# Dense stage: input tile double-buffered by step parity, with one load semaphore per slot

A Trainium2 kernel in raw Bass, reviewed for correctness before it was run.

## The reference

~~~python
import numpy as np
import jax
import jax.numpy as jnp
def _softmax(x, axis=-1):
    return jax.nn.softmax(x, axis=axis)
def _gelu(x):
    return jax.nn.gelu(x, approximate=True)
def _silu(x):
    return jax.nn.silu(x)
def _sigmoid(x):
    return jax.nn.sigmoid(x)
def _layernorm(x, axis=-1, eps=1e-05):
    m = jnp.mean(x, axis=axis, keepdims=True)
    v = jnp.var(x, axis=axis, keepdims=True)
    return (x - m) / jnp.sqrt(v + eps)
def _scatter_add(tgt, idx, src, axis=0):
    return tgt.at[idx].add(src)
def _segment_sum(src, seg, n):
    return jax.ops.segment_sum(src, seg, n)
kernel_name = 'mk_gnn_resnorm_d4_gnn_r64_f66bf6'
def setup_inputs(seed: int=0):
    np.random.seed(seed)
    _w = jnp.asarray
    def _rec_inputs():
        import jax
        import jax.numpy as jnp
        _gk = jax.random.key(seed)
        x = 0.0007147 + 1 * jax.random.normal(jax.random.fold_in(_gk, 1), (100000, 64), jnp.float32)
        src = jax.random.randint(jax.random.fold_in(_gk, 2), (25000,), 0, 100000, jnp.int32)
        dst = jax.random.randint(jax.random.fold_in(_gk, 3), (25000,), 0, 100000, jnp.int32)
        _o = jnp.argsort(dst, stable=True)
        src = src[_o]
        dst = dst[_o]
        edge_attr_3 = 0.00117183 + 1.0004 * jax.random.normal(jax.random.fold_in(_gk, 12), (25000, 3), jnp.float32)
        return (x, src, dst, edge_attr_3)
    x, src, dst, edge_attr_3 = _rec_inputs()
    def _L0_gnn_setup():
        import jax, jax.numpy as jnp
        import numpy as np
        M = 50000
        E = 12500
        C_IN = 64
        C_OUT = 64
        DIM = 3
        RADIUS = 1.0
        EPS = 1e-05
        def layer_norm(x, g, b):
            mu = jnp.mean(x, axis=-1, keepdims=True)
            var = jnp.mean((x - mu) ** 2, axis=-1, keepdims=True)
            return (x - mu) * jax.lax.rsqrt(var + EPS) * g + b
        key = jax.random.key(seed)
        ks = jax.random.split(key, 12)
        inv = 1.0 / np.sqrt(C_OUT)
        return {'source': jax.random.randint(ks[0], (E,), 0, M), 'target': jax.random.randint(ks[1], (E,), 0, M), 'features': jax.random.normal(ks[2], (M, C_IN), dtype=jnp.float32), 'hood_coords': jax.random.normal(ks[3], (E, DIM), dtype=jnp.float32), 'Wd1': jax.random.normal(ks[4], (DIM, C_OUT), dtype=jnp.float32) / np.sqrt(DIM), 'bd1': jnp.zeros((C_OUT,), jnp.float32), 'g1': jnp.ones((C_OUT,), jnp.float32), 'b1': jnp.zeros((C_OUT,), jnp.float32), 'Wd2': jax.random.normal(ks[5], (C_OUT, C_OUT), dtype=jnp.float32) * inv, 'bd2': jnp.zeros((C_OUT,), jnp.float32), 'g2': jnp.ones((C_OUT,), jnp.float32), 'b2': jnp.zeros((C_OUT,), jnp.float32), 'W1': jax.random.normal(ks[6], (C_IN, C_OUT), dtype=jnp.float32) / np.sqrt(C_IN), 'W2': jax.random.normal(ks[7], (C_IN, C_OUT), dtype=jnp.float32) / np.sqrt(C_IN), 'W3': jax.random.normal(ks[8], (C_IN, C_OUT), dtype=jnp.float32) / np.sqrt(C_IN)}
    _L0_gnn_all = _L0_gnn_setup()
    _L0_gnn_in = {k: v for k, v in _L0_gnn_all.items() if k in ('Wd1', 'bd1', 'g1', 'b1', 'Wd2', 'bd2', 'g2', 'b2', 'W1', 'W2', 'W3')}
    del _L0_gnn_all
    def _L1_gnn_setup():
        import jax, jax.numpy as jnp
        import numpy as np
        N_NODES = 100000
        N_EDGES = 15625
        D = 64
        BN_EPS = 1e-05
        L2_EPS = 1e-12
        key = jax.random.key(seed)
        ks = jax.random.split(key, 7)
        scale = 1.0 / np.sqrt(D)
        x = jax.random.normal(ks[0], (N_NODES, D), dtype=jnp.float32)
        edge_index = jax.random.randint(ks[1], (2, N_EDGES), 0, N_NODES, dtype=jnp.int64)
        W_l = jax.random.normal(ks[2], (D, D), dtype=jnp.float32) * scale
        W_r = jax.random.normal(ks[3], (D, D), dtype=jnp.float32) * scale
        b = jnp.zeros((D,), dtype=jnp.float32)
        gamma = jnp.ones((D,), dtype=jnp.float32)
        beta = jnp.zeros((D,), dtype=jnp.float32)
        return {'x': x, 'W_l': W_l, 'W_r': W_r, 'b': b, 'gamma': gamma, 'beta': beta, 'edge_index': edge_index}
    _L1_gnn_all = _L1_gnn_setup()
    _L1_gnn_in = {k: v for k, v in _L1_gnn_all.items() if k in ('W_l', 'W_r', 'b', 'gamma', 'beta')}
    del _L1_gnn_all
    def _L2_gnn_setup():
        import jax, jax.numpy as jnp
        import numpy as np
        N_NODES = 100000
        N_EDGES = 25000
        INPUT_DIM = 64
        H_DIM = 1
        key = jax.random.key(seed)
        k_h, k_src, k_dst, k_w, k_b = jax.random.split(key, 5)
        h = jax.random.normal(k_h, (N_NODES, INPUT_DIM), dtype=jnp.float32)
        src = jax.random.randint(k_src, (N_EDGES,), 0, N_NODES, dtype=jnp.int32)
        dst = jax.random.randint(k_dst, (N_EDGES,), 0, N_NODES, dtype=jnp.int32)
        W = jax.random.normal(k_w, (H_DIM, 2 * INPUT_DIM), dtype=jnp.float32) * 0.1
        b = jax.random.normal(k_b, (H_DIM,), dtype=jnp.float32) * 0.1
        return {'h': h, 'src': src, 'dst': dst, 'W': W, 'b': b}
    _L2_gnn_all = _L2_gnn_setup()
    _L2_gnn_in = {k: v for k, v in _L2_gnn_all.items() if k in ('W', 'b')}
    del _L2_gnn_all
    def _L3_gnn_setup():
        import jax, jax.numpy as jnp
        import numpy as np
        N_NODES = 100000
        N_EDGES = 25000
        N_FEATS = 64
        HID1 = 128
        HID2 = 128
        def _gcn_conv(x, src, dst, norm, W, b, n_nodes):
            h = x @ W.T
            msg = h[src] * norm[:, None]
            out = jax.ops.segment_sum(msg, dst, num_segments=n_nodes)
            return out + b
        key = jax.random.key(seed)
        ks = jax.random.split(key, 8)
        x = jax.random.normal(ks[0], (N_NODES, N_FEATS), dtype=jnp.float32)
        edge_index = jax.random.randint(ks[1], (2, N_EDGES), 0, N_NODES, dtype=jnp.int64)
        W1 = jax.random.normal(ks[2], (HID1, N_FEATS), dtype=jnp.float32) * (1.0 / np.sqrt(N_FEATS))
        b1 = jnp.zeros((HID1,), dtype=jnp.float32)
        W2 = jax.random.normal(ks[3], (HID2, HID1), dtype=jnp.float32) * (1.0 / np.sqrt(HID1))
        b2 = jnp.zeros((HID2,), dtype=jnp.float32)
        W3 = jax.random.normal(ks[4], (N_FEATS, HID2), dtype=jnp.float32) * (1.0 / np.sqrt(HID2))
        b3 = jnp.zeros((N_FEATS,), dtype=jnp.float32)
        return {'x': x, 'edge_index': edge_index, 'W1': W1, 'b1': b1, 'W2': W2, 'b2': b2, 'W3': W3, 'b3': b3}
    _L3_gnn_all = _L3_gnn_setup()
    _L3_gnn_in = {k: v for k, v in _L3_gnn_all.items() if k in ('W1', 'b1', 'W2', 'b2', 'W3', 'b3')}
    del _L3_gnn_all
    return {'x': x, 'src': src, 'dst': dst, 'edge_attr_3': edge_attr_3, 'L0_gnn_Wd1': _L0_gnn_in['Wd1'], 'L0_gnn_bd1': _L0_gnn_in['bd1'], 'L0_gnn_g1': _L0_gnn_in['g1'], 'L0_gnn_b1': _L0_gnn_in['b1'], 'L0_gnn_Wd2': _L0_gnn_in['Wd2'], 'L0_gnn_bd2': _L0_gnn_in['bd2'], 'L0_gnn_g2': _L0_gnn_in['g2'], 'L0_gnn_b2': _L0_gnn_in['b2'], 'L0_gnn_W1': _L0_gnn_in['W1'], 'L0_gnn_W2': _L0_gnn_in['W2'], 'L0_gnn_W3': _L0_gnn_in['W3'], 'L1_gnn_W_l': _L1_gnn_in['W_l'], 'L1_gnn_W_r': _L1_gnn_in['W_r'], 'L1_gnn_b': _L1_gnn_in['b'], 'L1_gnn_gamma': _L1_gnn_in['gamma'], 'L1_gnn_beta': _L1_gnn_in['beta'], 'L2_gnn_W': _L2_gnn_in['W'], 'L2_gnn_b': _L2_gnn_in['b'], 'L3_gnn_W1': _L3_gnn_in['W1'], 'L3_gnn_b1': _L3_gnn_in['b1'], 'L3_gnn_W2': _L3_gnn_in['W2'], 'L3_gnn_b2': _L3_gnn_in['b2'], 'L3_gnn_W3': _L3_gnn_in['W3'], 'L3_gnn_b3': _L3_gnn_in['b3']}
def reference(x, src, dst, edge_attr_3, L0_gnn_Wd1, L0_gnn_bd1, L0_gnn_g1, L0_gnn_b1, L0_gnn_Wd2, L0_gnn_bd2, L0_gnn_g2, L0_gnn_b2, L0_gnn_W1, L0_gnn_W2, L0_gnn_W3, L1_gnn_W_l, L1_gnn_W_r, L1_gnn_b, L1_gnn_gamma, L1_gnn_beta, L2_gnn_W, L2_gnn_b, L3_gnn_W1, L3_gnn_b1, L3_gnn_W2, L3_gnn_b2, L3_gnn_W3, L3_gnn_b3):
    import jax
    import jax.numpy as jnp
    def _L0_gnn_ref(source, target, features, hood_coords, Wd1, bd1, g1, b1, Wd2, bd2, g2, b2, W1, W2, W3):
        import jax, jax.numpy as jnp
        import numpy as np
        M = 50000
        E = 12500
        C_IN = 64
        C_OUT = 64
        DIM = 3
        RADIUS = 1.0
        EPS = 1e-05
        def layer_norm(x, g, b):
            mu = jnp.mean(x, axis=-1, keepdims=True)
            var = jnp.mean((x - mu) ** 2, axis=-1, keepdims=True)
            return (x - mu) * jax.lax.rsqrt(var + EPS) * g + b
        m = features.shape[0]
        x = hood_coords / RADIUS
        d = jax.nn.gelu(layer_norm(x @ Wd1 + bd1, g1, b1), approximate=False)
        d = jax.nn.gelu(layer_norm(d @ Wd2 + bd2, g2, b2), approximate=False)
        w1 = features @ W1
        w2 = features @ W2
        w3 = features @ W3
        logits = w1[target] - w2[source] + d
        seg_max = jax.ops.segment_max(logits, target, num_segments=m)
        seg_max = jnp.where(jnp.isfinite(seg_max), seg_max, 0.0)
        e = jnp.exp(logits - seg_max[target])
        denom = jax.ops.segment_sum(e, target, num_segments=m)
        a = e / denom[target]
        out = jax.ops.segment_sum(a * (w3[source] + d), target, num_segments=m)
        return out
    def _L1_gnn_ref(x, W_l, W_r, b, gamma, beta, edge_index):
        import jax, jax.numpy as jnp
        import numpy as np
        N_NODES = 100000
        N_EDGES = 15625
        D = 64
        BN_EPS = 1e-05
        L2_EPS = 1e-12
        src, dst = (edge_index[0], edge_index[1])
        n = x.shape[0]
        msgs = x[src]
        summed = jax.ops.segment_sum(msgs, dst, num_segments=n)
        deg = jax.ops.segment_sum(jnp.ones_like(src, dtype=x.dtype), dst, num_segments=n)
        agg = summed / jnp.maximum(deg, 1.0)[:, None]
        h = agg @ W_l + x @ W_r + b
        mu = jnp.mean(h, axis=0)
        var = jnp.mean(jnp.square(h - mu), axis=0)
        h = (h - mu) * jax.lax.rsqrt(var + BN_EPS) * gamma + beta
        h = jax.nn.relu(h)
        norm = jnp.maximum(jnp.sqrt(jnp.sum(jnp.square(h), axis=-1, keepdims=True)), L2_EPS)
        return h / norm
    def _L2_gnn_ref(h, src, dst, W, b):
        import jax, jax.numpy as jnp
        import numpy as np
        N_NODES = 100000
        N_EDGES = 25000
        INPUT_DIM = 64
        H_DIM = 1
        n = h.shape[0]
        x = jnp.concatenate([h[src], h[dst]], axis=-1)
        e = jax.nn.leaky_relu(x @ W.T + b)
        e_max = jax.ops.segment_max(e, dst, num_segments=n)
        e_exp = jnp.exp(e - e_max[dst])
        e_sum = jax.ops.segment_sum(e_exp, dst, num_segments=n)
        alpha = e_exp / e_sum[dst]
        out = jax.ops.segment_sum(h[src] * alpha, dst, num_segments=n)
        return out
    def _L3_gnn_ref(x, edge_index, W1, b1, W2, b2, W3, b3):
        import jax, jax.numpy as jnp
        import numpy as np
        N_NODES = 100000
        N_EDGES = 25000
        N_FEATS = 64
        HID1 = 128
        HID2 = 128
        def _gcn_conv(x, src, dst, norm, W, b, n_nodes):
            h = x @ W.T
            msg = h[src] * norm[:, None]
            out = jax.ops.segment_sum(msg, dst, num_segments=n_nodes)
            return out + b
        n = x.shape[0]
        loop = jnp.arange(n, dtype=edge_index.dtype)
        src = jnp.concatenate([edge_index[0], loop])
        dst = jnp.concatenate([edge_index[1], loop])
        deg = jax.ops.segment_sum(jnp.ones(dst.shape, dtype=x.dtype), dst, num_segments=n)
        dinv = jnp.where(deg > 0, jax.lax.rsqrt(deg), 0.0)
        norm = dinv[src] * dinv[dst]
        h = jax.nn.relu(_gcn_conv(x, src, dst, norm, W1, b1, n))
        h = jax.nn.relu(_gcn_conv(h, src, dst, norm, W2, b2, n))
        h = _gcn_conv(h, src, dst, norm, W3, b3, n)
        return jax.nn.softmax(h, axis=1)
    edge_index = jnp.stack([src, dst])
    x = _layernorm(x + _L0_gnn_ref(src, dst, x, edge_attr_3, L0_gnn_Wd1, L0_gnn_bd1, L0_gnn_g1, L0_gnn_b1, L0_gnn_Wd2, L0_gnn_bd2, L0_gnn_g2, L0_gnn_b2, L0_gnn_W1, L0_gnn_W2, L0_gnn_W3), axis=-1)
    x = _layernorm(x + _L1_gnn_ref(x, L1_gnn_W_l, L1_gnn_W_r, L1_gnn_b, L1_gnn_gamma, L1_gnn_beta, edge_index), axis=-1)
    x = _layernorm(x + _L2_gnn_ref(x, src, dst, L2_gnn_W, L2_gnn_b), axis=-1)
    x = _layernorm(x + _L3_gnn_ref(x, edge_index, L3_gnn_W1, L3_gnn_b1, L3_gnn_W2, L3_gnn_b2, L3_gnn_W3, L3_gnn_b3), axis=-1)
    return x
_drawn_inputs = setup_inputs
def setup_inputs(seed=0):
    import zlib
    import numpy as np
    out = dict(_drawn_inputs(seed))
    spreads = {'L0_gnn_bd1': (0.0, 0.1),
     'L0_gnn_g1': (1.0, 0.2),
     'L0_gnn_b1': (0.0, 0.447),
     'L0_gnn_bd2': (0.0, 0.296),
     'L0_gnn_g2': (1.0, 0.2),
     'L0_gnn_b2': (0.0, 0.458),
     'L1_gnn_b': (0.0, 2.0),
     'L1_gnn_gamma': (1.0, 0.592),
     'L1_gnn_beta': (0.0, 0.54),
     'L3_gnn_b1': (0.0, 0.8),
     'L3_gnn_b2': (0.0, 2.0),
     'L3_gnn_b3': (0.0, 2.0)}
    factors = {'L0_gnn_W1': 64.0, 'L3_gnn_W1': 8.0, 'L3_gnn_W2': 8.0, 'L3_gnn_W3': 6.828}
    for name, (base, spread) in spreads.items():
        noise = np.random.default_rng([zlib.crc32(name.encode()), seed]).standard_normal(out[name].shape)
        drawn = base * np.exp(spread * noise) if base else spread * noise
        out[name] = jnp.asarray(drawn.astype(out[name].dtype))
    for name, factor in factors.items():
        out[name] = (out[name] * factor).astype(out[name].dtype)
    return out
~~~

## The kernel before

This version passed the check below.

Parts that the change does not touch are left out, as marked.

~~~python
import math
import concourse.bass as bass
from concourse import mybir
from contextlib import ExitStack
F32 = mybir.dt.float32
I32 = mybir.dt.int32
BF16 = mybir.dt.bfloat16
ALU = mybir.AluOpType
ACT = mybir.ActivationFunctionType
AX = mybir.AxisListType.X
N = 100000
E = 25000
C = 64
H = 128
P = 128
CT = 4
CE = CT * P
ITERS = -(-E // (2 * CE))
EP = ITERS * 2 * CE
NT = EP // P
ST = 10
NODE_ROWS = 8
DN = P * NODE_ROWS
D_FULL = N // DN
D_REST = (N - D_FULL * DN) // NODE_ROWS
D_ITERS = D_FULL // 2
NONE = 1 << 20
EPS = 1e-5
BIG = 1e30
LN_EXP = "natural_log_exp_and_others"
class Plan:
    def __init__(self, nc, ctx):
        self.nc, self.ctx = nc, ctx
    def sb(self, name, shape, dt=F32):
        return self.ctx.enter_context(self.nc.sbuf_tensor(name, shape, dt))
    def dram(self, name, shape, dt=F32):
        return self.nc.dram_tensor(name, shape, dt, kind="Internal").ap()
class Stage:
# ... lines 39 to 44 left out
    def sb(self, name, shape, dt=F32):
        return self.ctx.enter_context(self.nc.sbuf_tensor(f"{self.name}_{name}", shape, dt))
    def ps(self, name, shape, dt=F32):
        return self.ctx.enter_context(self.nc.psum_tensor(f"{self.name}_{name}", shape, dt))
    def sem(self, name):
        s = self.nc.alloc_semaphore(f"{self.name}_{name}")
        self.sems.append(s)
        return s
    def pair(self, name):
        return [self.sem(f"{name}0"), self.sem(f"{name}1")]
    def __exit__(self, *a):
# ... lines 56 to 128 left out
def index_stage(nc, k, a):
    Q = NT // 2
# ... lines 131 to 242 left out
def mlp_and_gram_stage(nc, k, a):
    with Stage(nc, "mg") as g:
# ... lines 245 to 264 left out
        X = [g.sb(f"x{b}", [P, NODE_ROWS * C]) for b in range(2)]
        Y = [g.sb(f"y{b}", [P, NODE_ROWS * C]) for b in range(2)]
        Q = [g.sb(f"sq{b}", [P, NODE_ROWS * C]) for b in range(2)]
# ... lines 268 to 273 left out
        with nc.Block() as block:
# ... lines 275 to 316 left out
            def _(sp):
# ... lines 318 to 330 left out
                def load(j, b, parts, used=True):
                    if used:
                        sp.wait_ge(d["cen"], last_of(j - 1, b))
                    sp.dma_start(X[b][0:parts, :], node_rows(a["x"], 2 * j + b, parts)).then_inc(x_in[b], 16)
                def store(j, b, parts):
                    sp.wait_ge(d["norm"], last_of(j, b))
                    sp.dma_start(node_rows(k.x1, 2 * j + b, parts), Y[b][0:parts, :]).then_inc(x1_out[b], 16)
                load(0, 0, P, used=False)
                load(0, 1, P, used=False)
# ... lines 340 to 354 left out
            def _(pe):
# ... lines 356 to 386 left out
                with pe.Fori(0, ITERS) as j:
                    for b in range(2):
                        turn(j, b, 2)
                def gram(j, b, parts, first=False, last=False):
                    pe.wait_ge(d["norm"], last_of(j, b))
                    for n in range(NODE_ROWS):
# ... lines 393 to 459 left out
            def _(dve):
# ... lines 461 to 494 left out
                def norm(j, sizes):
                    for b in range(2):
                        dve.wait_ge(x_in[b], 16 * j + 16)
                        v.tensor_reduce(out=st[b][0:sizes[b], 0, :], in_=groups(X[b][0:sizes[b], :], NODE_ROWS),
                                        op=ALU.add, axis=AX).then_inc(d["sum"], 1)
# ... lines 500 to 522 left out
                v.tensor_copy(k.gram[0:C, P:P + 1], pG[:, C:C + 1])
def node_rows(ap, chunk, parts):
    v = ap[bass.ds(chunk * DN, parts * NODE_ROWS)]
    return v.rearrange("(p n) f -> p (n f)", n=NODE_ROWS)
def attention_stage(nc, k, a):
    with Stage(nc, "at") as g:
        pairs = lambda name, shape, dt=F32: [g.sb(f"{name}{b}", shape, dt) for b in range(2)]
        idx = pairs("idx", [P, 2 * CT], I32)
        G = pairs("G", [P, 2 * CT * C])
        W = pairs("W", [P, 2 * CT * C])
        V = pairs("V", [P, CE])
        XF = pairs("XF", [P, CE])
        anew = pairs("anew", [P, CE])
        L = pairs("L", [P, CE])
        M = pairs("M", [P, CE + 1])
        A = pairs("A", [P, CE])
        S = pairs("S", [P, CE])
        Y = pairs("Y", [P, 2 * CT * C])
        Q = pairs("Q", [P, 2 * CT * C])
        Z = pairs("Z", [P, CT * C])
        R = pairs("R", [P, CT * C])
# ... lines 544 to 557 left out
        with nc.Block() as block:
# ... lines 559 to 582 left out
            def _(sp):
                def load(j, used=True):
# ... lines 585 to 589 left out
                    for b in range(2):
                        sp.wait_ge(got[b], 32 * CT * j + 32 * CT)
                        if used:
                            sp.wait_ge(e["added"], last_of(j - 1, b))
                        sp.dma_start(W[b][:, :], G[b][:, :]).then_inc(copied[b], 16)
                def store(j):
                    for b in range(2):
                        sp.wait_ge(e["norm"], last_of(j, b))
# ... lines 598 to 683 left out
            def _(dve):
# ... lines 685 to 689 left out
                with dve.Fori(0, ITERS) as j:
# ... lines 691 to 752 left out
                    for b in range(2):
                        dve.wait_ge(e["ratio"], last_of(j, b))
                        v.tensor_tensor(groups(Z[b][:, :], CT), groups(Z[b][:, :], CT),
                                        W[b][:, :].rearrange("p (t w c) -> p t w c", t=CT, w=2)[:, :, 1, :],
                                        ALU.add).then_inc(e["added"], 1)
                    for b in range(2):
                        dve.wait_ge(e["added"], last_of(j, b))
                        v.tensor_reduce(out=zt[b][:, 0, :], in_=groups(Z[b][:, :], CT), op=ALU.add, axis=AX)\
                            .then_inc(e["zsum"], 1)
# ... lines 762 to 792 left out
def mean_stage(nc, k):
    with Stage(nc, "me") as g:
# ... lines 795 to 797 left out
        W = pairs("W", [P, CE])
        S = pairs("S", [P, CE])
        X = pairs("X", [P, CE])
        XM = pairs("XM", [P, CE])
# ... lines 802 to 810 left out
        with nc.Block() as block:
# ... lines 812 to 815 left out
            def _(sp):
# ... lines 817 to 827 left out
                def take(j, used=True):
                    for b in range(2):
# ... lines 830 to 832 left out
                        sp.dma_start(ends(W[b])[:, :, 0, :], groups(landing[b][:, :], CT)).then_inc(copied[b], 16)
                def store(j):
                    for b in range(2):
                        sp.wait_ge(e["mean"], last_of(j, b))
# ... lines 837 to 984 left out
def update_stage(nc, k):
    Q2 = NT // 2
    with Stage(nc, "up") as g:
        pairs = lambda name, shape, dt=F32: [g.sb(f"{name}{b}", shape, dt) for b in range(2)]
        X = pairs("X", [P, CE])
        R = pairs("R", [P, CT * C])
        XF = pairs("XF", [P, CE])
        RF = pairs("RF", [P, CE // 2])
        U = pairs("U", [P, 2 * CT * C])
        Q = pairs("Q", [P, 2 * CT * C])
        T = pairs("T", [P, CT * C])
# ... lines 996 to 1007 left out
        with nc.Block() as block:
            @block.sync
            def _(sp):
                def load(j, used=True):
                    for b in range(2):
                        if used:
                            sp.wait_ge(e["added"], last_of(j - 1, b))
                        i = 2 * j + b
                        sp.dma_start(ends(X[b])[:, :, 0, :], one(by_chunk(k.d1), i)).then_inc(x_in[b], 16)
                        sp.dma_start(ends(X[b])[:, :, 1, :], one(by_chunk(k.agg), i)).then_inc(x_in[b], 16)
                        sp.dma_start(groups(R[b][:, :], CT), one(by_chunk(k.s1), i)).then_inc(x_in[b], 16)
                def store(j):
                    for b in range(2):
                        sp.wait_ge(e["norm"], last_of(j, b))
# ... lines 1022 to 1036 left out
            def _(pe):
                t = nc.tensor
                with pe.Fori(0, ITERS) as j:
                    for b in range(2):
                        pe.wait_ge(x_in[b], 48 * j + 48)
                        pe.wait_ge(e["flat"], 2 * j)
                        for n in range(CT):
# ... lines 1044 to 1108 left out
            def _(dve):
                v = nc.vector
                U8 = lambda b: groups(U[b][:, :], 2 * CT)
                with dve.Fori(0, ITERS) as j:
# ... lines 1113 to 1122 left out
                    for b in range(2):
                        dve.wait_ge(e["scaled"], last_of(j, b))
                        v.tensor_tensor(U8(b)[:, 0:CT, :], U8(b)[:, 0:CT, :], ends(X[b])[:, :, 0, :], ALU.add)
                        v.tensor_tensor(U8(b)[:, CT:2 * CT, :], U8(b)[:, CT:2 * CT, :], groups(R[b][:, :], CT), ALU.add)\
                            .then_inc(e["added"], 1)
                    for b in range(2):
                        dve.wait_ge(e["added"], last_of(j, b))
                        v.tensor_reduce(out=st[b][:, 2, :], in_=U8(b), op=ALU.add, axis=AX).then_inc(e["sum"], 1)
                    for b in range(2):
# ... lines 1132 to 1155 left out
                dve.wait_ge(e["tail_pe"], 1)
                v.tensor_copy(dvq[:, :], pX[1][0:Q2, 0:2 * P]).then_inc(e["tail"], 1)
                v.tensor_tensor(dq[:, :], pX[0][0:Q2, 0:2 * P], k.lastq[:, :], ALU.mult).then_inc(e["tail"], 1)
                dve.wait_ge(e["tail"], 3)
                v.tensor_tensor_scan(left(cum[:, :]), left(more[:, :]), left(zero[:, :]), 1.0, ALU.mult, ALU.add)\
# ... lines 1161 to 1177 left out
def attention2_stage(nc, k):
    with Stage(nc, "a2") as g:
# ... lines 1180 to 1182 left out
        W = pairs("W", [P, CE])
        D = pairs("D", [P, CT * C])
        AD = pairs("AD", [P, CE])
        XF = pairs("XF", [P, CE])
        anew = pairs("anew", [P, CE])
        L = pairs("L", [P, CE])
        M = pairs("M", [P, CE + 1])
        A = pairs("A", [P, CE])
        S = pairs("S", [P, CE])
        Y = pairs("Y", [P, 2 * CT * C])
        Q = pairs("Q", [P, 2 * CT * C])
        T = pairs("T", [P, CT * C])
# ... lines 1195 to 1204 left out
        with nc.Block() as block:
# ... lines 1206 to 1209 left out
            def _(sp):
                def load(j, used=True):
# ... lines 1212 to 1216 left out
                    for b in range(2):
                        i = 2 * j + b
                        if used:
                            sp.wait_ge(e["added"], last_of(j - 1, b))
                        sp.dma_start(groups(D[b][:, :], CT), one(by_chunk(k.d2), i)).then_inc(own_in[b], 16)
                        sp.dma_start(AD[b][:, :], row(k.att_d[bass.ds(i * CE, CE)], CE).to_broadcast([P, CE]))\
                            .then_inc(own_in[b], 16)
                    for b in range(2):
# ... lines 1225 to 1228 left out
                        sp.dma_start(ends(W[b])[:, :, 1, :], groups(landing[b][:, :], CT)).then_inc(copied[b], 16)
                def store(j):
                    for b in range(2):
                        i = 2 * j + b
# ... lines 1233 to 1300 left out
            def _(dve):
# ... lines 1302 to 1308 left out
                with dve.Fori(0, ITERS) as j:
# ... lines 1310 to 1348 left out
                    for b in range(2):
                        dve.wait_ge(e["ratio"], last_of(j, b))
                        v.tensor_tensor(Y8(b)[:, 0:CT, :], Y8(b)[:, 0:CT, :], groups(D[b][:, :], CT), ALU.add)\
                            .then_inc(e["added"], 1)
                    for b in range(2):
                        dve.wait_ge(e["added"], last_of(j, b))
                        dve.wait_ge(e["own"], last_of(j, b))
                        v.tensor_reduce(out=st[b][:, 0, :], in_=Y8(b), op=ALU.add, axis=AX).then_inc(e["sum"], 1)
# ... lines 1357 to 1372 left out
def gcn1_stage(nc, k):
    with Stage(nc, "g1") as g:
# ... lines 1375 to 1377 left out
        W = pairs("W", [P, CE])
        SF = pairs("SF", [C, CE])
        T = pairs("T", [P, CE])
        HS = pairs("HS", [P, CT * H])
        HD = pairs("HD", [P, CT * H])
# ... lines 1383 to 1386 left out
        landed = g.pair("landed"); got = g.pair("got"); copied = g.pair("copied")
        own_in = g.pair("own_in"); rows_out = g.pair("rows_out")
        e = {n: g.sem(n) for n in ("staged", "passed", "starts", "turned", "flat", "summed", "product_s", "product_d",
                                   "relu_s", "scaled", "biased", "done_d")}
        sems = dict(staged=e["staged"], passed=e["passed"], landed=landed, got=got, copied=copied)
        with nc.Block() as block:
# ... lines 1393 to 1396 left out
            def _(sp):
                def load(j, used=True):
# ... lines 1399 to 1407 left out
                    for b in range(2):
                        sp.wait_ge(got[b], 16 * CT * j + 16 * CT)
                        sp.dma_start(ends(W[b])[:, :, 0, :], groups(landing[b][:, :], CT)).then_inc(copied[b], 16)
                def store(j):
                    for b in range(2):
                        sp.wait_ge(e["relu_s"], last_of(j, b))
# ... lines 1414 to 1418 left out
                with sp.Fori(0, ITERS - 1) as j:
                    load(j + 1)
                    store(j)
                store(ITERS - 1)
                for b in range(2):
                    sp.wait_ge(rows_out[b], 32 * ITERS)
# ... lines 1425 to 1492 left out
def gcn2_stage(nc, k):
    with Stage(nc, "g2") as g:
# ... lines 1495 to 1497 left out
        W = pairs("W", [P, CT * H])
        D = pairs("D", [P, CT * H])
        DR = pairs("DR", [P, CE])
        WF = pairs("WF", [P, CE])
        DF = pairs("DF", [P, CE])
        S = pairs("S", [P, CE])
        HS = pairs("HS", [P, CE])
        HD = pairs("HD", [P, CE])
        Z = pairs("Z", [P, 2 * CT * C])
# ... lines 1507 to 1509 left out
        pD = [g.ps(f"pD{b}", [P, CE]) for b in range(2)]
        landed = g.pair("landed"); got = g.pair("got"); copied = g.pair("copied")
        own_in = g.pair("own_in"); rows_out = g.pair("rows_out")
        e = {n: g.sem(n) for n in ("staged", "passed", "starts", "turned_s", "turned_d", "flat_s", "flat_d", "summed",
                                   "product_s", "product_d", "relu_s", "scaled", "relu_d", "third", "z_s", "z_d")}
        sems = dict(staged=e["staged"], passed=e["passed"], landed=landed, got=got, copied=copied)
        with nc.Block() as block:
# ... lines 1517 to 1520 left out
            def _(sp):
                def load(j, used=True):
# ... lines 1523 to 1535 left out
                    for b in range(2):
# ... lines 1537 to 1539 left out
                        sp.dma_start(W[b][:, :], landing[b][:, :]).then_inc(copied[b], 16)
                def store(j):
                    for b in range(2):
                        i = 2 * j + b
# ... lines 1544 to 1548 left out
                with sp.Fori(0, ITERS - 1) as j:
                    load(j + 1)
                    store(j)
                store(ITERS - 1)
                for b in range(2):
                    sp.wait_ge(rows_out[b], 32 * ITERS)
            @block.tensor
            def _(pe):
                t = nc.tensor
                with pe.Fori(0, ITERS) as j:
# ... lines 1559 to 1583 left out
                    for b in range(2):
                        pe.wait_ge(e["relu_s"], last_of(j, b))
                        pe.wait_ge(e["relu_d"], last_of(j, b))
                        for n in range(2 * CT):
                            h = HD[b] if n < CT else HS[b]
                            i = t.matmul(pA[b][:, n * C:n * C + C], h[:, n % CT * P:n % CT * P + P], k.w3[:, :],
                                         start=True, stop=True)
# ... lines 1591 to 1634 left out
def output_stage(nc, k, out):
    with Stage(nc, "ou") as g:
# ... lines 1637 to 1640 left out
        W = pairs("W", [P, CE])
        T = pairs("T", [P, CE])
        X3 = pairs("X3", [P, CT * C])
        O = pairs("O", [P, CT * C])
        Q = pairs("Q", [P, CT * C])
        F = pairs("F", [P, CT * C])
# ... lines 1647 to 1649 left out
        pO = [g.ps(f"pO{b}", [P, CT * C]) for b in range(2)]
        landed = g.pair("landed"); got = g.pair("got"); copied = g.pair("copied")
        own_in = g.pair("own_in"); scattered = g.pair("scattered")
        e = {n: g.sem(n) for n in ("staged", "passed", "starts", "turned", "flat", "summed", "totals", "scaled", "biased",
                                   "max", "less", "exp", "esum", "erec", "soft", "added", "sum", "cen", "sq", "sumsq",
                                   "ln", "dev", "norm", "put")}
        gp = nc.gpsimd
        with nc.Block() as block:
            @block.gpsimd
            def _(pool):
                in_tables, in_out = pool.to_reg(EP - 1), pool.to_reg(N - 1)
                def gather(j):
                    for b in range(2):
                        if not isinstance(j, int):
                            pool.wait_ge(copied[b], 16 * j)
                        gp.tensor_copy(idx[b][:, :], k.pos[:, bass.ds((2 * j + b) * CT, CT)])\
# ... lines 1666 to 1694 left out
            def _(sp):
                def load(j, used=True):
# ... lines 1697 to 1701 left out
                    for b in range(2):
# ... lines 1703 to 1706 left out
                        if used:
                            sp.wait_ge(e["added"], last_of(j - 1, b))
                        sp.dma_start(groups(X3[b][:, :], CT), one(by_chunk(k.x3), i)).then_inc(own_in[b], 16)
                    for b in range(2):
# ... lines 1711 to 1758 left out
            def _(dve):
# ... lines 1760 to 1765 left out
                with dve.Fori(0, ITERS) as j:
# ... lines 1767 to 1786 left out
                        v.tensor_tensor(O4(b), O4(b), over(st[b][:, 0, :], C), ALU.subtract).then_inc(e["less"], 1)
                    for b in range(2):
                        dve.wait_ge(e["exp"], last_of(j, b))
                        v.tensor_reduce(out=st[b][:, 1, :], in_=O4(b), op=ALU.add, axis=AX).then_inc(e["esum"], 1)
                    for b in range(2):
                        dve.wait_ge(e["esum"], last_of(j, b))
                        v.reciprocal(st[b][:, 0, :], st[b][:, 1, :]).then_inc(e["erec"], 1)
                    for b in range(2):
                        dve.wait_ge(e["erec"], last_of(j, b))
                        v.tensor_tensor(O4(b), O4(b), over(st[b][:, 0, :], C), ALU.mult).then_inc(e["soft"], 1)
                    for b in range(2):
                        dve.wait_ge(e["soft"], last_of(j, b))
                        v.tensor_tensor(O4(b), O4(b), groups(X3[b][:, :], CT), ALU.add).then_inc(e["added"], 1)
                    for b in range(2):
                        dve.wait_ge(e["added"], last_of(j, b))
                        v.tensor_reduce(out=st[b][:, 1, :], in_=O4(b), op=ALU.add, axis=AX).then_inc(e["sum"], 1)
                    for b in range(2):
                        dve.wait_ge(e["sum"], last_of(j, b))
                        v.scalar_tensor_tensor(O4(b), over(st[b][:, 1, :], C), -1.0 / C, O4(b), ALU.mult, ALU.add)\
                            .then_inc(e["cen"], 1)
                    for b in range(2):
                        dve.wait_ge(e["sq"], last_of(j, b))
                        v.tensor_reduce(out=st[b][:, 2, :], in_=groups(Q[b][:, :], CT), op=ALU.add, axis=AX)\
                            .then_inc(e["sumsq"], 1)
                    for b in range(2):
                        dve.wait_ge(e["dev"], last_of(j, b))
                        dve.wait_ge(scattered[b], 16 * CT * j)
                        v.tensor_tensor(groups(F[b][:, :], CT), O4(b), over(st[b][:, 3, :], C), ALU.mult)\
                            .then_inc(e["norm"], 1)
def reuse(eng, sem, value):
    if not (isinstance(value, int) and value == 0):
        eng.wait_ge(sem, value)
def dense_stage(nc, k, out):
    with Stage(nc, "de") as g:
        pairs = lambda name, shape, dt=F32: [g.sb(f"{name}{b}", shape, dt) for b in range(2)]
        G, F = NODE_ROWS, NODE_ROWS * C
        X = pairs("X", [P, F])
        XF = pairs("XF", [P, F])
        U = pairs("U", [P, F])
        Q = pairs("Q", [P, F])
        X3 = [pairs(f"X3{w}", [P, F]) for w in range(2)]
        UF = pairs("UF", [P, F])
        H1 = pairs("H1", [P, 2, F])
        H2 = pairs("H2", [P, 2, F])
        ZF = pairs("ZF", [P, F])
        O = pairs("O", [P, F])
        R = pairs("R", [P, F])
        st = pairs("st", [P, 9, G])
        pX = [g.ps(f"pX{b}", [P, F]) for b in range(2)]
        pU = [g.ps(f"pU{b}", [P, F]) for b in range(2)]
        pH = [[g.ps(f"pH{b}{h}", [P, F]) for h in range(2)] for b in range(2)]
        x_in = g.pair("x_in"); o_out = g.pair("o_out")
        e = {n: g.sem(n) for n in (
            "turned", "flat", "product", "relu", "sq", "sumsq", "clamped", "ln", "inv", "scaled", "added", "sum", "cen",
            "sq2", "sumsq2", "ln2", "dev", "norm", "turned3", "flat3", "first0", "first1", "hid0", "hid1", "second0",
            "second1", "deep0", "deep1", "third", "zflat", "back", "max", "less", "exp", "esum", "erec", "soft", "mixed",
            "sq4", "sumsq4", "ln4", "dev4", "norm4")}
        last = D_FULL // 2
        assert D_FULL % 2 == 1 and last % 2 == 0
        def sizes(q):
            return (P, D_REST) if isinstance(q, int) and q == last else (P, P)
        def schedule(eng, step):
            step(0, None, 1)
            with eng.Fori(0, last // 2 - 1) as j:
                step(2 * j + 1, 2 * j, 0)
                step(2 * j + 2, 2 * j + 1, 1)
            step(last - 1, last - 2, 0)
            step(last, last - 1, 1)
            step(None, last, 0)
        with nc.Block() as block:
            @block.sync
            def _(sp):
                def load(q):
                    for b in range(2):
                        reuse(sp, e["added"], 2 * q)
                        p = sizes(q)[b]
                        sp.dma_start(X[b][0:p, :], node_rows(k.x1, 2 * q + b, p)).then_inc(x_in[b], 16)
                def store(q):
                    for b in range(2):
                        p = sizes(q)[b]
                        sp.wait_ge(e["norm4"], last_of(q, b))
                        sp.dma_start(node_rows(out, 2 * q + b, p), O[b][0:p, :]).then_inc(o_out[b], 16)
                load(0)
                load(1)
                with sp.Fori(0, last - 2) as j:
                    load(j + 2)
                    store(j)
                load(last)
                store(last - 2)
                store(last - 1)
                store(last)
                for b in range(2):
                    sp.wait_ge(o_out[b], 16 * (last + 1))
            @block.tensor
            def _(pe):
                t = nc.tensor
                def step(q, r, w):
                    if q is not None:
                        for b, p in enumerate(sizes(q)):
                            pe.wait_ge(x_in[b], 16 * q + 16)
                            reuse(pe, e["flat"], 2 * q)
                            for n in range(G // 2):
                                i = t.transpose(pX[b][:, n * P:n * P + p], X[b][0:p, n * P:n * P + P],
                                                k.ident[0:p, 0:p])
                            i.then_inc(e["turned"], 1)
                    if r is not None:
                        for b, p in enumerate(sizes(r)):
                            pe.wait_ge(e["norm"], last_of(r, b))
                            reuse(pe, e["zflat"], 2 * r)
                            for n in range(G // 2):
                                i = t.transpose(pH[b][0][:, n * P:n * P + p], X3[w][b][0:p, n * P:n * P + P],
                                                k.ident[0:p, 0:p])
                            i.then_inc(e["turned3"], 1)
                    if q is not None:
                        for b, p in enumerate(sizes(q)):
                            pe.wait_ge(e["flat"], last_of(q, b))
                            reuse(pe, e["relu"], 2 * q)
                            t.matmul(pU[b][0:p, :], k.ones[0:1, 0:p], k.shift[:, :, :].rearrange("a n c -> a (n c)"),
                                     start=True, stop=False, skip_group_check=True)
                            for n in range(G // 2):
                                i = t.matmul(pU[b][0:p, n * P:n * P + P], XF[b][:, n * P:n * P + p], k.wbn_r[:, :],
                                             start=False, stop=n == G // 2 - 1, skip_group_check=True)
                            i.then_inc(e["product"], 1)
                    if r is not None:
                        for b in range(2):
                            pe.wait_ge(e["flat3"], last_of(r, b))
                            reuse(pe, e["less"], 2 * r)
                            for h in range(2):
                                rows = slice(h * C, h * C + C)
                                t.matmul(pH[b][h][:, :], k.w1[rows, :], UF[b][rows, :], start=True, stop=True)\
                                    .then_inc(e[f"first{h}"], 1)
                        for b in range(2):
                            for h in range(2):
                                pe.wait_ge(e[f"hid{h}"], last_of(r, b))
                                t.matmul(pH[b][h][:, :], k.w2[:, :], H1[b][:, h, :], start=True, stop=True)\
                                    .then_inc(e[f"second{h}"], 1)
                        for b in range(2):
                            for h in range(2):
                                pe.wait_ge(e[f"deep{h}"], last_of(r, b))
# ... lines 1926 to 1936 left out
            def _(act):
                s = nc.scalar
                s.preload_act_table_set(LN_EXP)
                def hidden(r, h):
                    for b in range(2):
                        act.wait_ge(e[f"first{h}"], last_of(r, b))
                        reuse(act, e[f"second{h}"], 2 * r)
                        s.activation(H1[b][:, h, :], pH[b][h][:, :], ACT.Relu, bias=k.col[:, 4:5])\
                            .then_inc(e[f"hid{h}"], 1)
                def deeper(r, h):
                    for b in range(2):
                        act.wait_ge(e[f"second{h}"], last_of(r, b))
                        reuse(act, e["third"], 2 * r)
                        s.activation(H2[b][:, h, :], pH[b][h][:, :], ACT.Relu, bias=k.col[:, 5:6])\
                            .then_inc(e[f"deep{h}"], 1)
                def step(q, r, w):
                    first = [] if q is None else [(b, slice(0, p)) for b, p in enumerate(sizes(q))]
                    second = [] if r is None else [(b, slice(0, p)) for b, p in enumerate(sizes(r))]
                    for b, p in first:
                        act.wait_ge(e["turned"], last_of(q, b))
                        reuse(act, e["product"], 2 * q)
                        s.activation(XF[b][:, :], pX[b][:, :], ACT.Copy).then_inc(e["flat"], 1)
                    for b, p in second:
                        act.wait_ge(e["turned3"], last_of(r, b))
                        reuse(act, e["first1"], 2 * r)
                        s.activation(UF[b][:, :], pH[b][0][:, :], ACT.Copy).then_inc(e["flat3"], 1)
                    for b, p in first:
                        act.wait_ge(e["product"], last_of(q, b))
                        reuse(act, e["norm"], 2 * q)
                        s.activation(U[b][p, :], pU[b][p, :], ACT.Relu).then_inc(e["relu"], 1)
                    for b, p in first:
                        act.wait_ge(e["relu"], last_of(q, b))
                        reuse(act, e["sumsq2"], 2 * q)
                        s.activation(Q[b][p, :], U[b][p, :], ACT.Square).then_inc(e["sq"], 1)
                    if r is not None:
                        hidden(r, 0)
                    for b, p in first:
                        act.wait_ge(e["clamped"], last_of(q, b))
                        s.activation(st[b][p, 1, :], st[b][p, 0, :], ACT.Ln, scale=2.0 ** 20).then_inc(e["ln"], 1)
                    for b, p in first:
                        act.wait_ge(e["ln"], last_of(q, b))
                        s.activation(st[b][p, 1, :], st[b][p, 1, :], ACT.Exp, scale=-0.5, bias=k.eps[p, 2:3])\
                            .then_inc(e["inv"], 1)
                    if r is not None:
                        hidden(r, 1)
                        deeper(r, 0)
                        deeper(r, 1)
                    for b, p in first:
                        act.wait_ge(e["cen"], last_of(q, b))
                        s.activation(Q[b][p, :], U[b][p, :], ACT.Square).then_inc(e["sq2"], 1)
                    for b, p in second:
                        act.wait_ge(e["third"], last_of(r, b))
                        reuse(act, e["back"], 2 * r)
                        s.activation(ZF[b][:, :], pH[b][0][:, :], ACT.Identity, bias=k.col[:, 6:7])\
                            .then_inc(e["zflat"], 1)
                    for b, p in first:
                        act.wait_ge(e["sumsq2"], last_of(q, b))
                        s.activation(st[b][p, 3, :], st[b][p, 3, :], ACT.Ln, scale=(1.0 + EPS) / C,
                                     bias=k.eps[p, 1:2]).then_inc(e["ln2"], 1)
                    for b, p in first:
                        act.wait_ge(e["ln2"], last_of(q, b))
                        s.activation(st[b][p, 4, :], st[b][p, 3, :], ACT.Exp, scale=-0.5).then_inc(e["dev"], 1)
                    for b, p in second:
                        act.wait_ge(e["less"], last_of(r, b))
                        s.activation(O[b][p, :], O[b][p, :], ACT.Exp).then_inc(e["exp"], 1)
                    for b, p in second:
                        act.wait_ge(e["mixed"], last_of(r, b))
                        s.activation(R[b][p, :], O[b][p, :], ACT.Square).then_inc(e["sq4"], 1)
                    for b, p in second:
                        act.wait_ge(e["sumsq4"], last_of(r, b))
                        s.activation(st[b][p, 7, :], st[b][p, 7, :], ACT.Ln, scale=1.0 / C, bias=k.eps[p, 0:1])\
                            .then_inc(e["ln4"], 1)
                    for b, p in second:
                        act.wait_ge(e["ln4"], last_of(r, b))
                        s.activation(st[b][p, 8, :], st[b][p, 7, :], ACT.Exp, scale=-0.5).then_inc(e["dev4"], 1)
                schedule(act, step)
            @block.gpsimd
            def _(pool):
                gp = nc.gpsimd
                def step(q, r, w):
                    if q is not None:
                        for b, p in enumerate(sizes(q)):
                            pool.wait_ge(e["scaled"], last_of(q, b))
                            gp.tensor_tensor(U[b][0:p, :], U[b][0:p, :], X[b][0:p, :], ALU.add)\
                                .then_inc(e["added"], 1)
                    if r is not None:
                        for b, p in enumerate(sizes(r)):
                            pool.wait_ge(e["erec"], last_of(r, b))
                            O8 = groups(O[b][0:p, :], G)
                            gp.tensor_tensor(O8, O8, over(st[b][0:p, 5, :], C), ALU.mult).then_inc(e["soft"], 1)
                schedule(pool, step)
            @block.vector
            def _(dve):
                v = nc.vector
                def step(q, r, w):
                    first = [] if q is None else [(b, slice(0, p)) for b, p in enumerate(sizes(q))]
                    second = [] if r is None else [(b, slice(0, p)) for b, p in enumerate(sizes(r))]
                    g8 = lambda t, b, p: groups(t[b][p, :], G)
                    for b, p in first:
                        dve.wait_ge(e["sq"], last_of(q, b))
                        v.tensor_reduce(out=st[b][p, 0, :], in_=g8(Q, b, p), op=ALU.add, axis=AX).then_inc(e["sumsq"], 1)
                    for b, p in first:
                        dve.wait_ge(e["sumsq"], last_of(q, b))
                        v.tensor_scalar(st[b][p, 0, :], st[b][p, 0, :], 1e-24, None, ALU.max)\
                            .then_inc(e["clamped"], 1)
                    for b, p in first:
                        dve.wait_ge(e["inv"], last_of(q, b))
                        v.tensor_tensor(g8(U, b, p), g8(U, b, p), over(st[b][p, 1, :], C), ALU.mult)\
                            .then_inc(e["scaled"], 1)
                    for b, p in first:
                        dve.wait_ge(e["added"], last_of(q, b))
                        v.tensor_reduce(out=st[b][p, 2, :], in_=g8(U, b, p), op=ALU.add, axis=AX).then_inc(e["sum"], 1)
                    for b, p in first:
                        dve.wait_ge(e["sum"], last_of(q, b))
                        v.scalar_tensor_tensor(g8(U, b, p), over(st[b][p, 2, :], C), -1.0 / C, g8(U, b, p),
                                               ALU.mult, ALU.add).then_inc(e["cen"], 1)
                    for b, p in first:
                        dve.wait_ge(e["sq2"], last_of(q, b))
                        v.tensor_reduce(out=st[b][p, 3, :], in_=g8(Q, b, p), op=ALU.add, axis=AX)\
                            .then_inc(e["sumsq2"], 1)
# ... lines 2057 to 2064 left out
                    for b, p in second:
                        dve.wait_ge(e["max"], last_of(r, b))
                        reuse(dve, o_out[b], 16 * r)
                        v.tensor_tensor(g8(O, b, p), groups(pH[b][1][p, :], G), over(st[b][p, 5, :], C),
                                        ALU.subtract).then_inc(e["less"], 1)
# ... lines 2070 to 2088 left out
_RAW = ["x", "edge_attr_3"] + ["L0_gnn_" + n for n in "Wd1 bd1 g1 b1 Wd2 bd2 g2 b2 W1 W2 W3".split()] + \
    ["L1_gnn_" + n for n in "W_l W_r b gamma beta".split()] + ["L2_gnn_W", "L2_gnn_b"] + \
    ["L3_gnn_b1", "L3_gnn_b2", "L3_gnn_b3"]
def kernel(**inputs):
# ... lines 2093 to 2106 left out
    for n, v in arrays.items():
        arrays[n] = v = np.ascontiguousarray(v)
        aps[n] = nc.dram_tensor("in_" + n, v.shape, mybir.dt.from_np(v.dtype), kind="ExternalInput").ap()
    out = nc.dram_tensor("out", (N, C), F32, kind="ExternalOutput").ap()
# ... lines 2111 to 2114 left out
~~~

## The change

The dense stage walks 98 chunks of nodes in 49 steps of two chunks, and until now the load of step q waited until step q-1 had added its input tile. This version keeps two sets of input tiles, even steps in `X[0]` and odd steps in `X[1]`, so a load's own wait is only for the step two earlier. Each slot and half has its own DMA semaphore. The sync engine's loop is unrolled by two so that each load names its slot at build time.

~~~diff
--- before.py
+++ after.py
@@ -1819,9 +1819,9 @@
 def dense_stage(nc, k, out):
     with Stage(nc, "de") as g:
         pairs = lambda name, shape, dt=F32: [g.sb(f"{name}{b}", shape, dt) for b in range(2)]
         G, F = NODE_ROWS, NODE_ROWS * C
-        X = pairs("X", [P, F])
+        X = [pairs(f"X{w}", [P, F]) for w in range(2)]
         XF = pairs("XF", [P, F])
         U = pairs("U", [P, F])
         Q = pairs("Q", [P, F])
         X3 = [pairs(f"X3{w}", [P, F]) for w in range(2)]
@@ -1834,9 +1834,9 @@
         st = pairs("st", [P, 9, G])
         pX = [g.ps(f"pX{b}", [P, F]) for b in range(2)]
         pU = [g.ps(f"pU{b}", [P, F]) for b in range(2)]
         pH = [[g.ps(f"pH{b}{h}", [P, F]) for h in range(2)] for b in range(2)]
-        x_in = g.pair("x_in"); o_out = g.pair("o_out")
+        x_in = [g.pair(f"x_in{w}_") for w in range(2)]; o_out = g.pair("o_out")
         e = {n: g.sem(n) for n in (
             "turned", "flat", "product", "relu", "sq", "sumsq", "clamped", "ln", "inv", "scaled", "added", "sum", "cen",
             "sq2", "sumsq2", "ln2", "dev", "norm", "turned3", "flat3", "first0", "first1", "hid0", "hid1", "second0",
             "second1", "deep0", "deep1", "third", "zflat", "back", "max", "less", "exp", "esum", "erec", "soft", "mixed",
@@ -1855,39 +1855,41 @@
             step(None, last, 0)
         with nc.Block() as block:
             @block.sync
             def _(sp):
-                def load(q):
-                    for b in range(2):
-                        reuse(sp, e["added"], 2 * q)
+                def load(q, w):
+                    for b in range(2):
+                        if not isinstance(q, int) or q >= 2:
+                            sp.wait_ge(e["added"], 2 * q - 2)
                         p = sizes(q)[b]
-                        sp.dma_start(X[b][0:p, :], node_rows(k.x1, 2 * q + b, p)).then_inc(x_in[b], 16)
+                        sp.dma_start(X[w][b][0:p, :], node_rows(k.x1, 2 * q + b, p)).then_inc(x_in[w][b], 16)
                 def store(q):
                     for b in range(2):
                         p = sizes(q)[b]
                         sp.wait_ge(e["norm4"], last_of(q, b))
                         sp.dma_start(node_rows(out, 2 * q + b, p), O[b][0:p, :]).then_inc(o_out[b], 16)
-                load(0)
-                load(1)
-                with sp.Fori(0, last - 2) as j:
-                    load(j + 2)
-                    store(j)
-                load(last)
-                store(last - 2)
-                store(last - 1)
-                store(last)
+                load(0, 0)
+                load(1, 1)
+                with sp.Fori(0, last // 2 - 1) as j:
+                    load(2 * j + 2, 0)
+                    store(2 * j)
+                    load(2 * j + 3, 1)
+                    store(2 * j + 1)
+                load(last, 0)
+                for q in range(last - 2, last + 1):
+                    store(q)
                 for b in range(2):
                     sp.wait_ge(o_out[b], 16 * (last + 1))
             @block.tensor
             def _(pe):
                 t = nc.tensor
                 def step(q, r, w):
                     if q is not None:
                         for b, p in enumerate(sizes(q)):
-                            pe.wait_ge(x_in[b], 16 * q + 16)
+                            pe.wait_ge(x_in[1 - w][b], 8 * q + (16 if w else 8))
                             reuse(pe, e["flat"], 2 * q)
                             for n in range(G // 2):
-                                i = t.transpose(pX[b][:, n * P:n * P + p], X[b][0:p, n * P:n * P + P],
+                                i = t.transpose(pX[b][:, n * P:n * P + p], X[1 - w][b][0:p, n * P:n * P + P],
                                                 k.ident[0:p, 0:p])
                             i.then_inc(e["turned"], 1)
                     if r is not None:
                         for b, p in enumerate(sizes(r)):
@@ -2016,9 +2018,9 @@
                 def step(q, r, w):
                     if q is not None:
                         for b, p in enumerate(sizes(q)):
                             pool.wait_ge(e["scaled"], last_of(q, b))
-                            gp.tensor_tensor(U[b][0:p, :], U[b][0:p, :], X[b][0:p, :], ALU.add)\
+                            gp.tensor_tensor(U[b][0:p, :], U[b][0:p, :], X[1 - w][b][0:p, :], ALU.add)\
                                 .then_inc(e["added"], 1)
                     if r is not None:
                         for b, p in enumerate(sizes(r)):
                             pool.wait_ge(e["erec"], last_of(r, b))
~~~

## The check

The check is the build for the chip, then a run in the instruction-level simulator with its race detector on. The run must end, and the outputs must be finite and agree with the reference within bounds. The ways it can end:

A. it passes
B. a data race: two accesses to the same memory (SBUF, PSUM or DRAM) that nothing orders, a PSUM bank conflict among them
C. a semaphore race: a wait that different increments can meet, or an increment or clear that is not ordered with a wait and can change what the wait sees
D. deadlock or hang: instructions wait on each other for ever, whether the build finds the cycle, the simulator stops, or the run times out
E. NaN or inf turns up in an output or on the way
F. wrong values: finite, but they differ from the reference by more than the check allows
G. a read of memory that was never written or still holds another tile's data, or an access out of bounds
H. the build refuses the kernel: no space, an operand or instruction that the hardware rules do not allow, or a check of the builder such as low-precision accumulation
I. the chip stops the program with an error

## The review, before the run

**Constants.** `N=100000` and `DN=1024` give `D_FULL=97`, `D_REST=84` and `last=48`. Steps run q = 0..48. `schedule` covers 0, then 1..46 in 23 trips, then 47, 48 and the drain.

**Slot choice.** Every `step(q, r, w)` call has w=1 for even q and w=0 for odd q: `step(0, None, 1)`, `step(2 * j + 1, 2 * j, 0)`, `step(2 * j + 2, 2 * j + 1, 1)`, `step(last - 1, last - 2, 0)`, `step(last, last - 1, 1)`. So `X[1 - w]` is slot 0 for even q and slot 1 for odd q. The loads agree: `load(2 * j + 2, 0)`, `load(2 * j + 3, 1)`, `load(last, 0)`. PE and Pool both use `1 - w`.

**Coverage on the sync engine.** `Fori(0, 23)` loads 2..47 and stores 0..45. Loads 0, 1 and 48 and stores 46..48 lie outside. Each step is loaded and stored once, and the final wait `16 * (last + 1)` = 784 matches 49 stores per half.

**Load counts.**
- Slot 0, even q: load number q/2+1 makes 8q+16, which is the w=1 branch. At q=48 the wait is 400, and 25 loads give 400.
- Slot 1, odd q: (q-1)/2+1 loads make 8q+8, the w=0 branch. At q=47 the wait is 384, and 24 loads give 384.

**Two loads in flight on one semaphore.** This is the risk of deeper prefetch, since DMA engines finish independently and a shared count could be filled by a later load. Here load q+2 is the next on the semaphore of load q. It waits for `added` of q, which follows PE's wait for load q. At most one load is in flight per `x_in[w][b]`.

**Reuse of X.** `sp.wait_ge(e["added"], 2 * q - 2)` asks for both additions of steps 0..q-2. At q=2 it needs 2, at q=3 it needs 4, and at q=48 it needs 94. Pool's read is then complete. PE's read precedes it through turned, flat, product, relu, sq, sumsq, clamped, ln, inv, scaled and added. Loads 0 and 1 go to untouched slots and need no wait.

**Ordering the old wait gave for free.** The old load of q waited for added(q-1). The buffers downstream have their own guards:
- `pX` is guarded by `flat` at 2q.
- `XF` is guarded by `product`.
- `pU` is guarded by `relu`.
- `U` is guarded by `norm`.
- `Q` is guarded by `sumsq2`.
- Slots 0 to 4 of `st` follow `norm` through the same chain.

Only the X transposes can start earlier, and they write only `pX`.

**Deadlock.** load(2j+2) needs added(2j). store(2j) needs norm4(2j) from step(2j+1, 2j), whose input was issued before that store. load(2j+3) needs added(2j+1), which comes from that same step. store(2j+1) needs step(2j+2, 2j+1), whose load precedes it. DVE's wait `o_out[b]` at 16r needs store(r-1), which is always issued in time. In the tail, load 48 waits on step 46, and steps 47 and 48 already have their loads queued.

**Space and names.** Two more pairs of 2 KiB tiles would be 8 KiB. One pair was already there, so the stage grows by 4 KiB per partition to about 61 KiB, well within SBUF unless persistent tiles are very large. The stage's 47 semaphores become 49. The names `X00`..`X11` and `x_in0_0`.. do not collide with `X300`.. or `XF0`. PSUM stays at eight banks.

**Shapes and expressions.** `sizes(q)` gives 84 partitions only for the integer 48, in load, transpose and addition alike. For 2j+3 the chunk reaches 95 at most. Multiplication and subtraction on loop values are already used elsewhere, as in `last_of(j - 1, b)`. `q >= 2` is evaluated only for integers.

**Numerics.** The arithmetic is unchanged.

**Least trusted place.** The omitted lines of the stage could still index `X[b]`. Their semaphores (`third`, `back`, `max`, `mixed`) point to H2, ZF, O, X3 and R. No visible use of `X` or `x_in` was left behind.

A 94%, B 1.5%, C 1%, D 1%, E 0.3%, F 0.7%, G 0.5%, H 0.9%, I 0.1%

Forecast: A.

## The result

The version passed the check.

## An earlier try

An earlier version of this change failed with a semaphore race:

~~~text
SemaphoreRace: PE (I-2362) waits for semaphore $100 de_x_in0 >= 16, which can be met by SP (I-2234) (incremented it to 16) and also by SP (I-2236) (incremented it to 32): on hardware the wait may pass after either.
~~~

From that version to this one:

~~~diff
--- before.py
+++ after.py
@@ -1829,19 +1829,19 @@
         H1 = pairs("H1", [P, 2, F])
         H2 = pairs("H2", [P, 2, F])
         ZF = pairs("ZF", [P, F])
         O = pairs("O", [P, F])
         R = pairs("R", [P, F])
         st = pairs("st", [P, 9, G])
         pX = [g.ps(f"pX{b}", [P, F]) for b in range(2)]
         pU = [g.ps(f"pU{b}", [P, F]) for b in range(2)]
         pH = [[g.ps(f"pH{b}{h}", [P, F]) for h in range(2)] for b in range(2)]
-        x_in = g.pair("x_in"); o_out = g.pair("o_out")
+        x_in = [g.pair(f"x_in{w}_") for w in range(2)]; o_out = g.pair("o_out")
         e = {n: g.sem(n) for n in (
             "turned", "flat", "product", "relu", "sq", "sumsq", "clamped", "ln", "inv", "scaled", "added", "sum", "cen",
             "sq2", "sumsq2", "ln2", "dev", "norm", "turned3", "flat3", "first0", "first1", "hid0", "hid1", "second0",
             "second1", "deep0", "deep1", "third", "zflat", "back", "max", "less", "exp", "esum", "erec", "soft", "mixed",
             "sq4", "sumsq4", "ln4", "dev4", "norm4")}
         last = D_FULL // 2
         assert D_FULL % 2 == 1 and last % 2 == 0
         def sizes(q):
             return (P, D_REST) if isinstance(q, int) and q == last else (P, P)
@@ -1855,19 +1855,19 @@
             step(None, last, 0)
         with nc.Block() as block:
             @block.sync
             def _(sp):
                 def load(q, w):
                     for b in range(2):
                         if not isinstance(q, int) or q >= 2:
                             sp.wait_ge(e["added"], 2 * q - 2)
                         p = sizes(q)[b]
-                        sp.dma_start(X[w][b][0:p, :], node_rows(k.x1, 2 * q + b, p)).then_inc(x_in[b], 16)
+                        sp.dma_start(X[w][b][0:p, :], node_rows(k.x1, 2 * q + b, p)).then_inc(x_in[w][b], 16)
                 def store(q):
                     for b in range(2):
                         p = sizes(q)[b]
                         sp.wait_ge(e["norm4"], last_of(q, b))
                         sp.dma_start(node_rows(out, 2 * q + b, p), O[b][0:p, :]).then_inc(o_out[b], 16)
                 load(0, 0)
                 load(1, 1)
                 with sp.Fori(0, last // 2 - 1) as j:
                     load(2 * j + 2, 0)
@@ -1879,19 +1879,19 @@
                     store(q)
                 for b in range(2):
                     sp.wait_ge(o_out[b], 16 * (last + 1))
             @block.tensor
             def _(pe):
                 t = nc.tensor
                 def step(q, r, w):
                     if q is not None:
                         for b, p in enumerate(sizes(q)):
-                            pe.wait_ge(x_in[b], 16 * q + 16)
+                            pe.wait_ge(x_in[1 - w][b], 8 * q + (16 if w else 8))
                             reuse(pe, e["flat"], 2 * q)
                             for n in range(G // 2):
                                 i = t.transpose(pX[b][:, n * P:n * P + p], X[1 - w][b][0:p, n * P:n * P + P],
                                                 k.ident[0:p, 0:p])
                             i.then_inc(e["turned"], 1)
                     if r is not None:
                         for b, p in enumerate(sizes(r)):
                             pe.wait_ge(e["norm"], last_of(r, b))
                             reuse(pe, e["zflat"], 2 * r)
~~~

## Which parts matter

Each of these was run through the same check:

- the change without its part at lines 1823 to 1823 (from `X = pairs("X", [P, F])`) of the kernel before: was refused by the build ("IndexError: too many indices for AP: access pattern is 1-dimensional, but 2 were indexed /   line 119, in build: dense_stage(nc, k, out) /   line 1857, in dense_stage: @block.sync")

## Why

Deeper prefetch has two dangers here: a load may overwrite a tile that is still being read, and a wait may be met by the wrong load.

**Load semaphore.** The earlier try decides this place. It had two tile slots and the same `added` wait, but both slots counted on `x_in[b]`. `load(0, 0)` and `load(1, 1)` issue four DMAs with no wait between them, in the order step 0 halves 0 and 1, then step 1 halves 0 and 1. The first and third both raise `de_x_in0`. The tool reported that PE's wait for 16 "can be met by SP (I-2234) (incremented it to 16) and also by SP (I-2236) (incremented it to 32)".

The Trainium skill's page "DMA: Bandwidth & Descriptors" gives the reason. A DMA's engines finish independently, so the early completions of a later DMA can fill the count while an earlier one has not fully landed.

The version before the change also used one semaphore per half, but `reuse(sp, e["added"], 2 * q)` held load q until step q-1 was added. Step q-1 had therefore already passed its own wait.

Now the increment goes to `x_in[w][b]`. The next load on the same semaphore is q+2, which waits for `added` to reach 2(q+2)-2 = 2q+2. That value includes both additions of step q, and those come after PE's wait for load q. One load per semaphore is outstanding.

**Wait values.** `8 * q + (16 if w else 8)` counts the loads of one slot. Even steps have w=1 and get 16, 32, 48 for q = 0, 2, 4, and 400 at q=48, the 25th load. Odd steps get 16, 32, 48 for q = 1, 3, 5, and 384 at q=47, the 24th load.

Exchanging the constants would stop the kernel (not run). In code order SP has `load(1, 1)` before its loop and load 3 in the first trip. PE has step 1 before step 3. PE at step 1 would wait for 24, while only load 1 had raised the semaphore, to 16. SP would hold load 3 until the additions of step 1, which depend on that PE wait.

**Tile reuse.** `sp.wait_ge(e["added"], 2 * q - 2)` covers steps 0 to q-2, and q-2 is the last user of the slot. Pool's read ends with that increment. PE's read precedes it through `turned`, `flat`, `product` and the rest of the chain. Waiting for 2q-4 would mean no wait at load 2, which could then overwrite a tile still in use and put two loads on one semaphore again (not run). From load 3 on, SP first waits in the store issued before the load for `norm4` of step q-3, whose PE work follows the X transposes of step q-2 in code order, so there the `added` wait is not the sole guard.

**Slot choice.** In `schedule`, w is 1 for even q and 0 for odd q, so `X[1 - w]` matches `load(2 * j + 2, 0)` and `load(2 * j + 3, 1)`. Indexing with `w` instead would make step 0 read the tile of step 1 (not run).

**Allocation.** Without the new `X`, the build stopped with an IndexError in the sync block. That shows the rest needs the nested list. It says nothing about ordering.

No run separates the `added` threshold or the two constants, so those arguments rest on counting. Nothing shown measures whether the prefetch saves time.

## On a chip

The pass shows no chip run and no timing, so the gain from prefetching stays open. The ordering of the loads should carry over: the skill page "DMA: Bandwidth & Descriptors" warns of two DMAs in flight on one semaphore, and by the code's `added` wait each `x_in[w][b]` has one outstanding.

## The review in hindsight

The forecast of A was right. The deciding step was the paragraph on two loads in flight: it named a shared count filled by a later load as the risk of deeper prefetch, then closed it with "load q+2 is the next on the semaphore of load q. It waits for `added` of q, which follows PE's wait for load q." That is the hazard on which the earlier try failed, and the reason the present version does not have it.

The counts at the far end (400 with 25 loads, 384 with 24) and the reuse thresholds at q = 2, 3 and 48 also stand when recounted. The remaining doubt was placed on omitted lines that might still index `X[b]`. The passing run shows no fault from them.

## What to carry to other kernels

When a change lets a second DMA start before the first has been consumed, recheck the semaphore as well as the buffer: a second tile slot does not make the wait safe if both loads can be in flight on one semaphore. Give each slot in flight its own semaphore, and check that the next load on it waits for something that follows the consumer's wait for the previous one. Then recount the wait values per slot, from the first use to the last.
